# A change to a kernel

A Trainium2 kernel in Tile for eight cores. Each change is traced through the code before it is run; then its result is given, and at the end why.

## The inputs

From the reference program:

~~~python
kernel_name = 'mk_xattn_ffn_d1_seqx_r4_301bf4'
~~~

The reference program's inputs, by name, type and shape, before any split over the cores:

~~~text
x: bfloat16 [4, 512, 512]
ctx_1024: bfloat16 [4, 512, 256]
L0_xattn_Wq: bfloat16 [128, 256]
L0_xattn_bq: bfloat16 [128]
L0_xattn_Wk: bfloat16 [128, 256]
L0_xattn_bk: bfloat16 [128]
L0_ffn_gate_w: bfloat16 [512, 1536]
L0_ffn_up_w: bfloat16 [512, 1536]
L0_ffn_down_w: bfloat16 [1536, 512]
L0_ffn_gate_scale: bfloat16 [1536]
L0_ffn_up_scale: bfloat16 [1536]
L0_ffn_down_scale: bfloat16 [512]
~~~

## The kernel

This version passes the check below.

~~~python
from concourse import mybir
from concourse.masks import make_identity
BF = mybir.dt.bfloat16
F32 = mybir.dt.float32
U16 = mybir.dt.uint16
ALU = mybir.AluOpType
ACTF = mybir.ActivationFunctionType
AX = mybir.AxisListType
ET = mybir.EngineType
GROUPS = [list(range(8))]
def input_shard_spec():
    ab = ("core_a", "core_b")
    return {
        "x": (ab, "hbm", None),
        "ctx_1024": (ab, None, None),
        "L0_ffn_gate_w": (ab, "hbm"),
        "L0_ffn_up_w": (ab, "hbm"),
        "L0_ffn_down_w": (ab, "hbm"),
    }
def kernel(tc, ins, outs):
    nc = tc.nc
    out = outs[0]
    x_d, ctx_d = ins["x"], ins["ctx_1024"]
    gw_d, uw_d, dw_d = ins["L0_ffn_gate_w"], ins["L0_ffn_up_w"], ins["L0_ffn_down_w"]
    v, a, g, pe = nc.vector, nc.scalar, nc.gpsimd, nc.tensor
    with tc.sbuf_pool(name="sb", bufs=1) as sb, tc.psum_pool(name="ps", bufs=1) as ps, tc.manual_schedule(
        engines={ET.PE, ET.DVE, ET.Activation, ET.Pool, ET.SP}
    ):
        def S(shape, dt, name):
            return sb.tile(shape, dt, name=name)
        def P(shape, dt, tag, bufs):
            return ps.tile(shape, dt, tag=tag, bufs=bufs, name="ps_" + tag)
        ctx_sb = S([128, 4, 256], BF, "ctx_sb")
        wqk_sb = S([128, 2, 256], BF, "wqk_sb")
        bqk = S([1, 2, 128], BF, "bqk")
        ones = S([1, 1], BF, "ones")
        rows = S([24, 128], BF, "rows")
        x_sb = S([128, 2, 512], BF, "x_sb")
        gw = S([128, 768], BF, "gw")
        uw = S([128, 768], BF, "uw")
        dw = S([128, 3, 256], BF, "dw")
        dsc = S([128, 512], BF, "dsc")
        ident = S([128, 128], BF, "ident")
        mhalf = S([128, 1], F32, "mhalf")
        warm = S([128, 512], BF, "warm")
        order = [(0, 0), (1, 0), (0, 1), (1, 1), (0, 2), (1, 2), (2, 0), (2, 1), (2, 2)]
        mine = [[S([128, 256], BF, f"m{w}{c}") for c in range(3)] for w in range(3)]
        allw = [[S([128, 8, 256], BF, f"aw{w}{c}") for c in range(3)] for w in range(3)]
        oall = [[S([128, 8, 256], BF, f"oa{j}{h}") for h in range(2)] for j in range(2)]
        ob = [[S([128, 256], BF, f"ob{j}{h}") for h in range(2)] for j in range(2)]
        pieces = [(j, h) for j in range(2) for h in range(2)]
        cc_cm = tc.collective(
            replica_groups=GROUPS,
            sems=13,
            shared_outs=[allw[w][c][:] for w, c in order] + [oall[j][h][:] for j, h in pieces],
        )
        cc = cc_cm.__enter__()
        inc = [0]
        def send(i, dst, src):
            inc[0] = cc.remote_dma_broadcast_einops(dst[:], src[:], remote_sem=cc.sems[i], repeat="R p f -> S p R f")
        def send_w(i):
            w, c = order[i]
            send(i, allw[w][c], mine[w][c])
        ctx_v = ctx_d[0].rearrange("(k p) c -> p k c", p=128)
        rowv = lambda name: ins[name].rearrange("(o d) -> o d", o=1)
        nc.sync.dma_start(out=ctx_sb[:, 0:2, :], in_=ctx_v[:, 0:2, :])
        nc.sync.dma_start(out=wqk_sb[:, 1, :], in_=ins["L0_xattn_Wk"][:, :])
        nc.sync.dma_start(out=ctx_sb[:, 2:4, :], in_=ctx_v[:, 2:4, :])
        nc.sync.dma_start(out=wqk_sb[:, 0, :], in_=ins["L0_xattn_Wq"][:, :])
        for j in range(2):
            nc.sync.dma_start(out=x_sb[:, j, :], in_=x_d[0, j * 128:(j + 1) * 128, :])
        nc.sync.dma_start(out=gw[:, 0:256], in_=gw_d[:, 0:256])
        nc.sync.dma_start(out=uw[:, 0:256], in_=uw_d[:, 0:256])
        nc.sync.dma_start(out=gw[:, 256:768], in_=gw_d[:, 256:768])
        nc.sync.dma_start(out=uw[:, 256:768], in_=uw_d[:, 256:768])
        nc.sync.dma_start(out=dw[:], in_=dw_d.rearrange("(k p) c -> p k c", p=128))
        v.memset(warm[:], 0.0)
        v.memset(ones[:], 1.0)
        make_identity(nc, ident[:])
        g.dma_start(out=bqk[:, 1, :], in_=rowv("L0_xattn_bk"))
        g.dma_start(out=bqk[:, 0, :], in_=rowv("L0_xattn_bq"))
        g.memset(mhalf[:], -0.5)
        g.dma_start(out=rows[0:12, :], in_=ins["L0_ffn_gate_scale"].rearrange("(o d) -> o d", d=128))
        g.dma_start(out=rows[12:24, :], in_=ins["L0_ffn_up_scale"].rearrange("(o d) -> o d", d=128))
        g.dma_start(
            out=dsc[:], in_=ins["L0_ffn_down_scale"].rearrange("(o d) -> o d", o=1).broadcast_to([128, 512])
        )
        edum = S([1, 1], F32, "edum")
        a.activation(out=edum[:], in_=warm[0:1, 0:1], func=ACTF.Exp)
        def warmup(n, cols=128, tag="x", bufs=4):
            wps = P([128, 512], F32, tag, bufs)
            for _ in range(n):
                pe.matmul(wps[:, 0:cols], lhsT=warm[:, 0:128], rhs=warm[:, 0:cols], start=True, stop=True)
        warmup(4, 512, "t", 2)
        ex = [S([128, 768], BF, f"ex{w}") for w in range(3)]
        wfull = (gw[:], uw[:], dw[:].rearrange("p k c -> p (k c)"))
        def quant_exp(w, c0, c1):
            cs = slice(c0 * 256, c1 * 256)
            v.tensor_scalar(out=ex[w][:, cs].bitcast(U16), in0=wfull[w][:, cs].bitcast(U16), scalar1=0x7F80, scalar2=None, op0=ALU.bitwise_and)
            v.tensor_scalar(out=ex[w][:, cs], in0=ex[w][:, cs], scalar1=2.0 ** -6, scalar2=24.0, op0=ALU.max, op1=ALU.mult)
        def quant_round(eng, w, c):
            t = sb.tile([128, 256], BF, tag="qt", bufs=3, name="qt")
            e = ex[w][:, c * 256:(c + 1) * 256]
            eng.tensor_tensor(out=t[:], in0=wfull[w][:, c * 256:(c + 1) * 256], in1=e, op=ALU.add)
            eng.tensor_tensor(out=mine[w][c][:], in0=t[:], in1=e, op=ALU.subtract)
        def stats_rstd(mv, name):
            rstd = S([128, 1], F32, name)
            v.tensor_scalar(out=mv[:, 1:2], in0=mv[:, 1:2], scalar1=1e-5, scalar2=None, op0=ALU.add)
            g.tensor_tensor(out=rstd[:], in0=mv[:, 1:2], in1=mhalf[:], op=ALU.pow)
            return rstd
        st1 = S([128, 2, 6], F32, "st1")
        mv1 = [S([128, 2], F32, f"mv1{j}") for j in range(2)]
        rst1 = []
        xn = S([128, 2, 512], BF, "xn")
        def ln1_stats(j):
            v.bn_stats(out=st1[:, j, :], in_=x_sb[:, j, :])
        def ln1_aggr(j):
            v.bn_aggr(out=mv1[j][:], in_=st1[:, j, :])
            rst1.append(stats_rstd(mv1[j], f"rstd1{j}"))
        ctxT = S([128, 2, 512], BF, "ctxT")
        wT = S([128, 2, 2, 128], BF, "wT")
        qkT = S([128, 2, 512], BF, "qkT")
        bqf = S([128, 2], F32, "bqf")
        copy = lambda eng: v.tensor_copy if eng == 0 else a.copy
        def ctx_T(h, eng):
            p = P([128, 2, 256], BF, "t", 2)
            for nk in range(2):
                for ck in range(2):
                    pe.transpose(p[:, ck, nk * 128:(nk + 1) * 128], ctx_sb[:, 2 * h + nk, ck * 128:(ck + 1) * 128], ident[:])
            copy(eng)(out=ctxT[:, :, h * 256:(h + 1) * 256], in_=p[:])
        def w_T(w, eng):
            p = P([128, 2, 128], BF, "a", 2)
            for ck in range(2):
                pe.transpose(p[:, ck, :], wqk_sb[:, w, ck * 128:(ck + 1) * 128], ident[:])
            copy(eng)(out=wT[:, w, :, :], in_=p[:])
        def proj(w, h):
            p = P([128, 256], F32, "x", 4)
            for ck in range(2):
                pe.matmul(p[:], lhsT=wT[:, w, ck, :], rhs=ctxT[:, ck, h * 256:(h + 1) * 256], start=ck == 0, stop=ck == 1)
            return p
        def proj_ev(p, w, h, eng):
            o = qkT[:, w, h * 256:(h + 1) * 256]
            if eng == 0:
                v.tensor_scalar(out=o, in0=p[:], scalar1=bqf[:, w:w + 1], scalar2=None, op0=ALU.add)
            else:
                a.activation(out=o, in_=p[:], func=ACTF.Identity, bias=bqf[:, w:w + 1])
        ctx_T(0, 0)
        w_T(1, 1)
        ctx_T(1, 0)
        w_T(0, 1)
        warmup(2, 256)
        ln1_stats(0)
        ln1_stats(1)
        bps = P([128, 2], F32, "t", 2)
        k0 = proj(1, 0)
        for w in (1, 0):
            pe.matmul(bps[:, w:w + 1], lhsT=bqk[:, w, :], rhs=ones[:], start=True, stop=True)
        v.tensor_copy(out=bqf[:], in_=bps[:])
        k1 = proj(1, 1)
        q0 = proj(0, 0)
        q1 = proj(0, 1)
        proj_ev(k0, 1, 0, 1)
        proj_ev(k1, 1, 1, 0)
        proj_ev(q0, 0, 0, 1)
        proj_ev(q1, 0, 1, 0)
        attnT = S([128, 4, 512], BF, "attnT")
        xnT = S([128, 4, 256], BF, "xnT")
        eng_e = {}
        e_s = {}
        def energy(mt):
            p = P([128, 512], F32, *(("a", 2) if mt < 2 else ("x", 4)))
            pe.matmul(p[:], lhsT=qkT[:, 0, mt * 128:(mt + 1) * 128], rhs=qkT[:, 1, :], start=True, stop=True)
            eng_e[mt] = p
        def rowmax(mt):
            nmax = S([128, 1], F32, f"nmax{mt}")
            v.tensor_reduce(out=nmax[:], in_=eng_e[mt][:], axis=AX.X, op=ALU.max, negate=True)
            e = S([128, 512], BF, f"e{mt}")
            ssum = S([128, 1], F32, f"ssum{mt}")
            a.activation(out=e[:], in_=eng_e[mt][:], func=ACTF.Exp, bias=nmax[:], accum_out=ssum[:])
            e_s[mt] = (e, ssum)
        rs_s = [S([128, 1], F32, f"rs{mt}") for mt in range(4)]
        def recip(mt):
            v.reciprocal(out=rs_s[mt][:], in_=e_s[mt][1][:])
        def norm(mt):
            e, ssum = e_s[mt]
            rs = rs_s[mt]
            en = S([128, 512], BF, f"en{mt}")
            v.tensor_scalar(out=en[:], in0=e[:], scalar1=rs[:], scalar2=None, op0=ALU.mult)
            p = P([128, 4, 128], BF, "t", 2)
            for nk in range(4):
                pe.transpose(p[:, nk, :], en[:, nk * 128:(nk + 1) * 128], ident[:])
            return p
        def evac(mt, p, eng):
            (v.tensor_copy if eng == 0 else a.copy)(out=attnT[:, :, mt * 128:(mt + 1) * 128], in_=p[:])
        x2p = [[None, None], [None, None]]
        def residual(hh):
            for j in range(2):
                x2p[j][hh] = P([128, 256], F32, "x", 4)
                pe.matmul(x2p[j][hh][:], lhsT=ident[:], rhs=x_sb[:, j, hh * 256:(hh + 1) * 256], start=True, stop=False)
        def xm(mt):
            for j in range(2):
                for nk in range(4):
                    pe.matmul(
                        x2p[j][mt // 2][:, (mt % 2) * 128:(mt % 2 + 1) * 128], lhsT=xnT[:, nk, j * 128:(j + 1) * 128],
                        rhs=attnT[:, nk, mt * 128:(mt + 1) * 128], start=False, stop=(mt % 2 == 1 and nk == 3),
                    )
        def ln1_norm(j):
            v.tensor_scalar(out=xn[:, j, :], in0=x_sb[:, j, :], scalar1=mv1[j][:, 0:1], scalar2=rst1[j][:], op0=ALU.subtract, op1=ALU.mult)
        def xn_T(j):
            p = P([128, 4, 128], BF, "a", 2)
            for nk in range(4):
                pe.transpose(p[:, nk, :], xn[:, j, nk * 128:(nk + 1) * 128], ident[:])
            a.copy(out=xnT[:, :, j * 128:(j + 1) * 128], in_=p[:])
        for mt in range(4):
            energy(mt)
        kp = P([128, 256], F32, "x", 4)
        def keep(n):
            for _ in range(n):
                pe.matmul(kp[:], lhsT=warm[:, 0:128], rhs=warm[:, 0:256], start=True, stop=True)
        keep(14)
        ln1_aggr(0)
        ln1_aggr(1)
        quant_exp(0, 0, 1)
        for mt in range(4):
            rowmax(mt)
        quant_round(g, 0, 0)
        send_w(0)
        recip(0)
        ln1_norm(0)
        pt0 = norm(0)
        xn_T(0)
        evac(0, pt0, 1)
        recip(1)
        ln1_norm(1)
        pt1 = norm(1)
        xn_T(1)
        evac(1, pt1, 1)
        recip(2)
        quant_exp(1, 0, 1)
        quant_round(g, 1, 0)
        send_w(1)
        pt2 = norm(2)
        residual(0)
        recip(3)
        quant_exp(0, 1, 3)
        quant_round(g, 0, 1)
        send_w(2)
        pt3 = norm(3)
        evac(2, pt2, 0)
        xm(0)
        sdum = S([128, 1], F32, "sdum")
        a.activation(out=sdum[:], in_=mhalf[:], func=ACTF.Silu)
        evac(3, pt3, 0)
        xm(1)
        residual(1)
        xm(2)
        quant_exp(1, 1, 3)
        quant_round(g, 1, 1)
        st2 = S([128, 2, 2, 6], F32, "st2")
        mv2 = [S([128, 2], F32, f"mv2{j}") for j in range(2)]
        rst2 = [None, None]
        v.bn_stats(out=st2[:, 0, 0, :], in_=x2p[0][0][:])
        xm(3)
        v.bn_stats(out=st2[:, 1, 0, :], in_=x2p[1][0][:])
        sc = S([128, 24], F32, "sc")
        p = P([128, 24], BF, "t", 2)
        pe.transpose(p[:], rows[:], ident[:24, :24])
        v.tensor_copy(out=sc[:], in_=p[:])
        warmup(6, 256, "a", 2)
        xc = S([128, 2, 512], BF, "xc")
        hs = [slice(0, 256), slice(256, 512)]
        dgl = [S([128, 128], BF, f"dgl{j}") for j in range(2)]
        def ln2_stats(j):
            v.bn_stats(out=st2[:, j, 1, :], in_=x2p[j][1][:])
            v.bn_aggr(out=mv2[j][:], in_=st2[:, j, :, :])
            rst2[j] = stats_rstd(mv2[j], f"rstd2{j}")
        def ln2_diag(j):
            v.tensor_scalar(out=dgl[j][:], in0=ident[:], scalar1=rst2[j][:], scalar2=-1.0, op0=ALU.mult, op1=ALU.mult)
        xlT = S([128, 4, 256], BF, "xlT")
        def ln2_T(j):
            for k2 in range(2):
                p = P([128, 2, 128], F32, ("t", "a")[k2], 2)
                for hk in range(2):
                    pe.matmul(p[:, hk, :], lhsT=xc[:, j, (2 * k2 + hk) * 128:(2 * k2 + hk + 1) * 128], rhs=dgl[j][:], start=True, stop=True)
                (v.tensor_copy if k2 == 0 else a.copy)(out=xlT[:, 2 * k2:2 * k2 + 2, j * 128:(j + 1) * 128], in_=p[:])
        ln2_stats(0)
        ln2_stats(1)
        for j, hh in ((0, 0), (0, 1), (1, 1)):
            a.activation(out=xc[:, j, hs[hh]], in_=x2p[j][hh][:], func=ACTF.Identity, bias=mv2[j][:, 0:1], scale=-1.0)
        v.tensor_scalar(out=xc[:, 1, hs[0]], in0=x2p[1][0][:], scalar1=mv2[1][:, 0:1], scalar2=-1.0, op0=ALU.subtract, op1=ALU.mult)
        ln2_diag(0)
        ln2_diag(1)
        ln2_T(0)
        ln2_T(1)
        send_w(3)
        quant_round(g, 0, 2)
        send_w(4)
        quant_round(g, 1, 2)
        send_w(5)
        x2 = S([128, 2, 512], F32, "x2")
        fT = S([128, 12, 256], BF, "fT")
        its = [it for c in range(3) for it in (2 * c, 2 * c + 1, 6 + 2 * c, 7 + 2 * c)]
        waited = set()
        for n, it in enumerate(its):
            half, c, o = it // 6, (it % 6) // 2, (it % 2) * 128
            for w in (0, 1):
                i = order.index((w, c))
                if i not in waited:
                    waited.add(i)
                    cc.wait_inc(cc.sems[i], inc[0], acquire=[allw[w][c][:]])
            pg = P([128, 256], F32, "a", 2)
            pu = P([128, 256], F32, "t", 2)
            for w, pp in ((0, pg), (1, pu)):
                if n:
                    for hk in range(4):
                        pe.matmul(pp[:], lhsT=allw[w][c][:, hk * 2 + half, o:o + 128], rhs=xlT[:, hk, :], start=hk == 0, stop=hk == 3)
            if n == 0:
                for j in range(2):
                    for w, pp in ((0, pg), (1, pu)):
                        ts = slice(j * 128, (j + 1) * 128)
                        for hk in range(4):
                            pe.matmul(pp[:, ts], lhsT=allw[w][c][:, hk * 2 + half, o:o + 128], rhs=xlT[:, hk, ts], start=hk == 0, stop=hk == 3)
            s = sb.tile([128, 256], BF, tag="s", bufs=3, name="s")
            a.activation(out=s[:], in_=pg[:], func=ACTF.Silu, scale=sc[:, it:it + 1])
            v.scalar_tensor_tensor(out=fT[:, it, :], in0=pu[:], scalar=sc[:, 12 + it:13 + it], in1=s[:], op0=ALU.mult, op1=ALU.mult)
            if n == 0:
                quant_exp(2, 0, 3)
            if n in (1, 2, 3):
                quant_round(v, 2, n - 1)
                send_w(5 + n)
            if n in (4, 5):
                for hh in range(2):
                    v.tensor_copy(out=x2[:, n - 4, hh * 256:(hh + 1) * 256], in_=x2p[n - 4][hh][:])
        for c in range(3):
            cc.wait_inc(cc.sems[6 + c], inc[0], acquire=[allw[2][c][:]])
        for q, (j, h) in enumerate(pieces):
            p = P([128, 256], F32, "x", 4)
            for n, ik in enumerate(its):
                gq, c = ik // 3, ik % 3
                pe.matmul(p[:], lhsT=fT[:, ik, j * 128:(j + 1) * 128], rhs=allw[2][c][:, 2 * gq + h, :], start=n == 0, stop=n == 11)
            t = sb.tile([128, 256], F32, tag="ot", bufs=2, name="ot")
            cs = slice(h * 256, (h + 1) * 256)
            v.tensor_tensor(out=t[:], in0=p[:], in1=dsc[:, cs], op=ALU.mult)
            v.tensor_tensor(out=ob[j][h][:], in0=t[:], in1=x2[:, j, cs], op=ALU.add)
            send(9 + q, oall[j][h], ob[j][h])
        od = out.rearrange("b (s j p) (h c) -> j h p (b s) c", s=2, j=2, h=2)
        for q, (j, h) in enumerate(pieces):
            cc.wait_inc(cc.sems[9 + q], inc[0], acquire=[oall[j][h][:]])
        for q, (j, h) in enumerate(pieces):
            nc.sync.dma_start(out=od[j, h], in_=oall[j][h][:])
        cc_cm.__exit__(None, None, None)
~~~

## The check

Each version is built for the chip and then run in the instruction-level simulator with its race detector on. The run must end, and the outputs must be finite and agree with the reference within bounds. A version can fail by a data race, a semaphore race, a deadlock, NaN or inf, wrong values, a read of memory that it has not written, or a refusal by the build. The simulator fills memory that was never written with NaN and refuses most reads of bytes that still belong to an earlier tile. Tile gives a tile its slot at its first write; tiles of one tag take their slots in the order in which the code first writes them, while other ready work may be reordered; a deadlock over slots is found when the kernel is built. The race detector takes semaphore waits and drains, with what follows from them, as order. Queue order serves between TensorE's matmuls and transposes, except in the row-tile case below; on another engine it does not order a compute instruction's write after an earlier compute instruction's read, whatever the distance. It also counts as data races, when nothing orders them, two engines on one PSUM bank and 32-partition quadrant, reads included; two matmuls from different row tiles of one tiling mode into one bank and quadrant; and two Pool instructions in which different Q7 cores both read or both write the same 16 partitions, the cores being counted from each operand's start partition. A wait on an engine's compute instruction covers its earlier compute instructions. Most reads of SBUF or PSUM bytes last written under another tensor's name are refused, padding included.

## Change 1, to the kernel above

~~~diff
--- before.py
+++ after.py
@@ -1,4 +1,10 @@
 from concourse import mybir
+from concourse.libnrt import (
+    TRN2_NUM_CORES_PER_NODE,
+    PhysicalAddress,
+    get_dma_mask_from_physical,
+    logical_to_physical_core_id,
+)
 from concourse.masks import make_identity
 BF = mybir.dt.bfloat16
 F32 = mybir.dt.float32
@@ -8,6 +14,12 @@
 AX = mybir.AxisListType
 ET = mybir.EngineType
 GROUPS = [list(range(8))]
+NODE = TRN2_NUM_CORES_PER_NODE
+PIECES = [(0, 0, 256), (0, 256, 256), (1, 0, 256), (1, 256, 256)]
+def route_to_rank0(arm):
+    rank = arm.logical % 8
+    phys0 = logical_to_physical_core_id(arm.logical - rank, arm.node_id_4, trn_type="TRN2")
+    return rank, PhysicalAddress.from_phys(phys0), get_dma_mask_from_physical(arm.pa.phys, phys0)
 def input_shard_spec():
     ab = ("core_a", "core_b")
     return {
@@ -46,13 +58,12 @@
         order = [(0, 0), (1, 0), (0, 1), (1, 1), (0, 2), (1, 2), (2, 0), (2, 1), (2, 2)]
         mine = [[S([128, 256], BF, f"m{w}{c}") for c in range(3)] for w in range(3)]
         allw = [[S([128, 8, 256], BF, f"aw{w}{c}") for c in range(3)] for w in range(3)]
-        oall = [[S([128, 8, 256], BF, f"oa{j}{h}") for h in range(2)] for j in range(2)]
-        ob = [[S([128, 256], BF, f"ob{j}{h}") for h in range(2)] for j in range(2)]
-        pieces = [(j, h) for j in range(2) for h in range(2)]
+        oall = [S([128, 7, n], BF, f"oa{q}") for q, (_, _, n) in enumerate(PIECES)]
+        ob = [S([128, n], BF, f"ob{q}") for q, (_, _, n) in enumerate(PIECES)]
         cc_cm = tc.collective(
             replica_groups=GROUPS,
-            sems=13,
-            shared_outs=[allw[w][c][:] for w, c in order] + [oall[j][h][:] for j, h in pieces],
+            sems=9 + len(PIECES),
+            shared_outs=[allw[w][c][:] for w, c in order] + [o[:] for o in oall],
         )
         cc = cc_cm.__enter__()
         inc = [0]
@@ -333,19 +344,32 @@
                     v.tensor_copy(out=x2[:, n - 4, hh * 256:(hh + 1) * 256], in_=x2p[n - 4][hh][:])
         for c in range(3):
             cc.wait_inc(cc.sems[6 + c], inc[0], acquire=[allw[2][c][:]])
-        for q, (j, h) in enumerate(pieces):
-            p = P([128, 256], F32, "x", 4)
+        for q, (j, c0, nc_) in enumerate(PIECES):
+            p = P([128, nc_], F32, "x", 4)
             for n, ik in enumerate(its):
                 gq, c = ik // 3, ik % 3
-                pe.matmul(p[:], lhsT=fT[:, ik, j * 128:(j + 1) * 128], rhs=allw[2][c][:, 2 * gq + h, :], start=n == 0, stop=n == 11)
-            t = sb.tile([128, 256], F32, tag="ot", bufs=2, name="ot")
-            cs = slice(h * 256, (h + 1) * 256)
+                h, o = c0 // 256, c0 % 256
+                pe.matmul(p[:], lhsT=fT[:, ik, j * 128:(j + 1) * 128], rhs=allw[2][c][:, 2 * gq + h, o:o + nc_], start=n == 0, stop=n == 11)
+            t = sb.tile([128, nc_], F32, tag="ot", bufs=2, name="ot")
+            cs = slice(c0, c0 + nc_)
             v.tensor_tensor(out=t[:], in0=p[:], in1=dsc[:, cs], op=ALU.mult)
-            v.tensor_tensor(out=ob[j][h][:], in0=t[:], in1=x2[:, j, cs], op=ALU.add)
-            send(9 + q, oall[j][h], ob[j][h])
-        od = out.rearrange("b (s j p) (h c) -> j h p (b s) c", s=2, j=2, h=2)
-        for q, (j, h) in enumerate(pieces):
-            cc.wait_inc(cc.sems[9 + q], inc[0], acquire=[oall[j][h][:]])
-        for q, (j, h) in enumerate(pieces):
-            nc.sync.dma_start(out=od[j, h], in_=oall[j][h][:])
+            v.tensor_tensor(out=ob[q][:], in0=t[:], in1=x2[:, j, cs], op=ALU.add)
+        for arm in tc.SwitchCoreId([ET.Pool], n=128):
+            rank, to, mask = route_to_rank0(arm)
+            for q in range(len(PIECES)):
+                if rank:
+                    cc.remote_dma(
+                        oall[q][:, rank - 1, :], ob[q][:], remote_sem=cc.sems[9 + q],
+                        pid=to.pnc, routing_id=to.rid, dma_engine_mask=mask,
+                    )
+                else:
+                    total = 0
+                    for r in range(1, 8):
+                        src = logical_to_physical_core_id(arm.logical + r, arm.node_id_4, trn_type="TRN2")
+                        total += bin(get_dma_mask_from_physical(src, arm.pa.phys)).count("1")
+                    cc.wait_inc(cc.sems[9 + q], total, acquire=[oall[q][:]])
+        od = out.rearrange("b (s j p) c -> j p (b s) c", s=2, j=2)
+        for q, (j, c0, n) in enumerate(PIECES):
+            nc.sync.dma_start(out=od[j, :, 0, c0:c0 + n], in_=ob[q][:])
+            nc.sync.dma_start(out=od[j, :, 1:8, c0:c0 + n], in_=oall[q][:])
         cc_cm.__exit__(None, None, None)
~~~

### Trace

1. The diff, hunk by hunk.
- Imports: four names for core ids and DMA routes.
- `NODE`, `PIECES` and `route_to_rank0`: `NODE` has no user. `PIECES` holds (0,0,256), (0,256,256), (1,0,256), (1,256,256).
- Allocation: `oall` becomes four tiles [128, 7, 256] BF and `ob` four tiles [128, 256] BF. `sems=9 + len(PIECES)`, and `shared_outs` gets the new `oall`.
- Tail loop: same tag "x" for PSUM and "ot" for SBUF, with columns taken from `c0`.
- Exchange: four broadcasts become four `cc.remote_dma` calls on ranks 1 to 7 and four waits on rank 0, in a Pool switch.
- Output: eight SP stores instead of four, from `ob` and from `oall`.

2. Semaphore count. `9 + len(PIECES)` is 13, as in `sems=13`. Indices 0 to 8 serve the weight pieces (`order` has nine entries), and 9 + q gives 9 to 12. No index collides.

3. Space. One old `oall` tile holds 8·256·2 = 4096 bytes per partition, and four hold 16384. The new ones hold 7·256·2 = 3584 each, 14336 in all. `ob` keeps 512 bytes per tile. SBUF use shrinks by 2048 bytes per partition.

4. Tail arithmetic. q=0: j=0, c0=0, so h=0 and o=0, and the rhs is `allw[2][c][:, 2 * gq + 0, 0:256]`. q=1: c0=256, so h=1 and o=0. q=3: j=1, c0=256, so again h=1 and o=0. These are the operands of the old loop. `cs` is 0:256 or 256:512, as before. `start=n == 0` over twelve matmuls is unchanged.

5. Slots. Each `p` is [128, 256] F32, 1024 bytes, in one bank of tag "x" with four slots. The old holders of those slots are the `x2p` tiles, last read by the copies into `x2` at n = 4 and 5. The new loop takes the slots in the same order at the same places. `t` alternates between two "ot" slots, written and read on DVE alone, and Tile supplies the waits. No new PSUM access appears.

6. Can SP store `ob[q]` too early? `v.tensor_tensor(out=ob[q][:], ...)` writes it, and `nc.sync.dma_start(..., in_=ob[q][:])` reads the same tile, so Tile tracks the dependency across the two engines. The Pool-issued remote DMA reads `ob[q]` also; two readers do not conflict. `ob[q]` has one slot and is never rewritten, so no later write meets those reads.

7. Output shapes. The old view paired eight slots with `(b s)`, s=2, so b=4. The stride of b is 512 rows and that of s is 256 rows, so `(b s)` merges to eight steps of 256 rows. `od[j, :, 0, c0:c0 + n]` is [128, 256], matching `ob[q]`. `od[j, :, 1:8, ...]` is [128, 7, 256], matching `oall[q]`. The shapes build.

8. Destination slots. Rank 1 writes `oall[q][:, 0, :]`, rank 4 slot 3, rank 7 slot 6. On rank 0, slot r−1 is stored at index r. Seven senders fill seven disjoint slots, so no two remote writes overlap. On rank 0, `od[j, :, 0]` from `ob` is its own row group. Rank 0 therefore gets the whole output.

9. Does rank 0's wait count match? Each sender uses `get_dma_mask_from_physical(arm.pa.phys, phys0)`, source first and rank 0 second. Rank 0 sums the ones of `get_dma_mask_from_physical(src, arm.pa.phys)` for r = 1 to 7, the same argument order and the same pairs. If each engine of the mask posts one increment, `total` is reached only when all seven have landed. That agrees with the Trainium skill on DMA, where each participating engine's last descriptor posts a +1 after its data and only the full count means that all data landed. The body of `remote_dma` is not printed, so its increment per engine stays open. One semaphore per piece keeps pieces apart, and a full sum leaves no room for an early pass.

10. Deadlock? Ranks 1 to 7 only send in the switch; rank 0 only waits. The sends need `ob`, which needs the weight broadcasts, all issued before this point on every core. No cycle forms. The arm for rank 0 has `logical - rank` equal to itself, and `phys0` is unused there.

11. Now the other side of the switch, on ranks 1 to 7. Who writes `oall` there? The old line `send(9 + q, oall[j][h], ob[j][h])` delivered to every core, with a wait on every core. Both are gone. The remaining writer is `cc.remote_dma(oall[q][:, rank - 1, :], ...)` with `pid=to.pnc`, `routing_id=to.rid`, whose `to` is always rank 0. On rank 3, say, it names `oall[q][:, 2, :]`, but the bytes land on rank 0. There is no memset of `oall` and no local copy.

12. Does rank 3 read those bytes? `nc.sync.dma_start(out=od[j, :, 1:8, c0:c0 + n], in_=oall[q][:])` stands after the switch, outside any arm, on SP; the switch lists only `ET.Pool`. So all eight cores issue it. On rank 3 it reads 7·256 BF elements per partition, four times, that nothing has written on that core. The only `acquire=[oall[q][:]]` is in the arm of rank 0.

13. Could a local write hide behind `shared_outs`? The list only names the tiles to the collective; no printed line gives them contents, and `allw` of the same list is filled by broadcasts. The bytes hold the NaN fill, and the stores carry it into `out` on seven cores. Rank 3 moreover stores its own block at index 0, which is rank 0's row group. The version serves only a reader of rank 0's output. Whether the check looks at rank 0 alone is not in the printed lines. That is the one way past this fault, and the one-sided design suggests that the output of rank 0 may be all that counts.

14. Weighing. Slots, shapes, counts and PSUM close. The read in step 12 is certain on every schedule on ranks 1 to 7, and precedes any comparison of values; NaN in their outputs follows from it. The forecast is a read of never-written `oall` on the cores other than rank 0, with a real chance of passing if such a copy is tolerated and only rank 0's output is compared.

Verdict before the run: it reads memory that it has not written, or goes out of bounds (chance of passing: 42 in 100).

### Result

The version read memory that it had not written, or went out of bounds.

~~~text
concourse.bass_interp.WorkerFailure: Worker process crashed during simulation: 2 (exit code 1), 3 (exit code 1), 4 (exit code 1), 5 (exit code 1), 6 (exit code 1), 7 (exit code 1), 8 (exit code 1)
Worker 2 raised RuntimeError: Attempt to read data for sbuf tensor oa0_133 (id: 37) accessed memory that's uninitialized
(The other workers' errors are in this exception's `raised`, and on stderr.)
~~~

## Trying a fix

Step 12 found it: `oa0_133` is `oall[0]`, which the SP store reads on every core. Workers 2 to 8, likely ranks 1 to 7, crashed. The stores must run only where the gather lands, so they move into rank 0's arm, behind its declared count.

~~~diff
--- before.py
+++ after.py
@@ -355,5 +355,6 @@
             v.tensor_tensor(out=t[:], in0=p[:], in1=dsc[:, cs], op=ALU.mult)
             v.tensor_tensor(out=ob[q][:], in0=t[:], in1=x2[:, j, cs], op=ALU.add)
-        for arm in tc.SwitchCoreId([ET.Pool], n=128):
+        od = out.rearrange("b (s j p) c -> j p (b s) c", s=2, j=2)
+        for arm in tc.SwitchCoreId([ET.Pool, ET.SP], n=128):
             rank, to, mask = route_to_rank0(arm)
             for q in range(len(PIECES)):
@@ -369,7 +370,6 @@
                         total += bin(get_dma_mask_from_physical(src, arm.pa.phys)).count("1")
                     cc.wait_inc(cc.sems[9 + q], total, acquire=[oall[q][:]])
-        od = out.rearrange("b (s j p) c -> j p (b s) c", s=2, j=2)
-        for q, (j, c0, n) in enumerate(PIECES):
-            nc.sync.dma_start(out=od[j, :, 0, c0:c0 + n], in_=ob[q][:])
-            nc.sync.dma_start(out=od[j, :, 1:8, c0:c0 + n], in_=oall[q][:])
+                    j, c0, n = PIECES[q]
+                    nc.sync.dma_start(out=od[j, :, 0, c0:c0 + n], in_=ob[q][:])
+                    nc.sync.dma_start(out=od[j, :, 1:8, c0:c0 + n], in_=oall[q][:])
         cc_cm.__exit__(None, None, None)
~~~

No core but rank 0 reads `oall` now, and there each store waits for its arm's count before it reads. Tile sizes and semaphore indices stay. The first risk is that the check reads `out` on ranks 1 to 7, which store nothing. The others are the two-engine switch and a wrong `total`, which the crash may have hidden. The one-sided gather makes a comparison of rank 0 alone the likelier case. Chance of passing: 72 in 100.

The patched version passed the check.

The pass bears out that the `oall[q]` stores on ranks 1 to 7 were the fault, and it shows that this check accepts a version in which those ranks store nothing; the patched version was not run on a chip. The words "each store waits for its arm's count" hold only for the `oall[q]` stores: `acquire=` does not name `ob[q]`, so no `ob[q]` store waits for the count of its own piece. The patch cures the fault, since no core now stores a receive buffer that was not filled. It gives up the `ob[q]` store on ranks 1 to 7, a move that no run tested alone.

## Why change 1 failed

The simulator refuses most reads of bytes never written on the core that reads them, these stores' reads of `oall[q]` included; a remote DMA fills only its destination core. `wait_inc` executes nothing itself, and the join pads the other arms up to the largest total, so ranks 1 to 7 neither hang nor receive data. Before the change, broadcasts filled every core's `oall`, and every core's readers waited for them.

The refusal is the simulator's rule. A chip run (not run) would copy leftover SBUF bytes into `out` on those cores; whether that matters depends on how `out` is shared or used there, which is not printed.

The trace in hindsight. The forecast before the first run was right. Steps 11 and 12 decided it, and they hold.

Step 10 is false in "rank 0 only waits": `cc.wait_inc` executes nothing and holds no engine; later accesses to `oall[q]` wait. It also passes over the join, whose padding keeps ranks 1 to 7 from hanging.

Step 13 is false in "the stores carry it into `out` on seven cores", as is step 14's "NaN in their outputs": the simulator refused the read on those seven workers.

Step 13's doubt is settled for this check: the patched version, in which only rank 0 stores, passed. But step 13 is false in calling a check of rank 0 alone "the one way past this fault": the simulator refuses the unwritten read on whichever core issues it, whatever outputs are compared. Step 9's open increment count held in the simulator, since the patched version keeps the same sum.

To carry over. When a broadcast becomes a gather to one rank, check that every core that reads the receive buffer, in a store included, has had the bytes it reads written. Here only rank 0 has, so the reads belong where only rank 0 runs them; a wait declared in its arm does not put data on the other ranks.
